# A change to a kernel

A Trainium2 kernel in raw Bass. Each change is traced through the code before it is run; then its result is given, and at the end why.

## The inputs

From the reference program:

~~~python
kernel_name = 'mk_prb_d1_jaxref_r8_8f213f'
~~~

The reference program's inputs, by name, type and shape:

~~~text
L0_attn_x: float32 [4, 1024, 128]
L0_attn_W_attn: float32 [384, 128]
L0_attn_W_proj: float32 [128, 128]
L0_attn_lora_attn_A: float32 [128, 64]
L0_attn_lora_attn_B: float32 [64, 384]
L0_attn_lora_proj_A: float32 [128, 64]
L0_attn_lora_proj_B: float32 [64, 128]
L0_attn_bn_gamma: float32 [384]
L0_attn_bn_beta: float32 [384]
L0_ffn_W_fc: float32 [512, 128]
L0_ffn_ln_w: float32 [512]
L0_ffn_ln_b: float32 [512]
L0_ffn_W_proj: float32 [128, 512]
~~~

## The kernel

This version passes the check below. Parts that the changes do not touch are left out, as marked.

~~~python
from contextlib import ExitStack
import concourse.bass as bass
from concourse import mybir
F32, F16, BF16 = mybir.dt.float32, mybir.dt.float16, mybir.dt.bfloat16
ALU = mybir.AluOpType
ACT = mybir.ActivationFunctionType
AXX = mybir.AxisListType.X
REDUCE_ABSMAX = bass.bass_isa.ReduceOp.absmax
P = 128
BATCH, T, C, R, H = 4, 1024, 128, 64, 512
TOKENS = BATCH * T
NT = TOKENS // P
GT = 4
NG = NT // GT
QT = T // P
HC = H // P
LN_EPS, BN_EPS, Q_EPS = 1e-5, 1e-5, 1e-6
XS = 16.0
MS = 16.0
ZS = 64.0
ES = 4096.0
SLOTS = 2
MASKED = -float(2 ** 36)
ORDER = [0, 2, 4, 6, 7, 5, 3, 1]
CHUNKS = [1 if i < GT else 2 for i in ORDER]
CHUNK0 = [sum(CHUNKS[:k]) for k in range(QT)]
BATCH_CHUNKS = sum(CHUNKS)
LN_BLOCKS = [(0, 4), (4, 8), (8, 16), (16, 24), (24, 32)]
LN_BLOCK_OF = [next(i for i, (a, b) in enumerate(LN_BLOCKS) if a <= GT * g < b) for g in range(NG)]
XN_SLOTS = 4
XT_BANKS = [5, 6]
ZT_BANKS = [2, 3, 5, 6]
W_FC, W_PF, W_QKV, W_QKVT, W_O, W_OT, W_COLS = 0, 512, 1024, 1408, 1792, 1920, 2048
N_COLS = 2 * HC + 6
L_AT, L_B, L_PAT, L_PB, L_END = 0, 128, 512, 640, 768
def block_kernel(nc, x_d, w_d, lora_d, out_d):
    x_v = x_d.rearrange("b (n p) c -> p (b n) c", p=P)
    out_v = out_d.rearrange("b (n p) c -> p (b n) c", p=P)
    with ExitStack() as ctx:
        def sb(name, shape, dt=F32):
            return ctx.enter_context(nc.sbuf_tensor(name, shape, dt))
        def sem(name):
            return ctx.enter_context(nc.semaphore(name))
        x_sb = sb("x_sb", [P, NT, C])
        w_sb = sb("w_sb", [P, W_COLS + N_COLS])
        lora_sb = sb("lora_sb", [R, L_END])
        ident = sb("ident", [P, P])
# ... lines 48 to 50 left out
        az = sb("az", [R, 3, 3 * C])
        neg_half = sb("neg_half", [P, 2 * GT])
# ... lines 53 to 61 left out
        table_in = sb("table_in", [P, 1])
        table_out = sb("table_out", [P, 2])
# ... lines 64 to 73 left out
        ffn_scale = sb("ffn_scale", [P, 2])
        wm = sb("wm", [P, 3, C])
        wmT = sb("wmT", [P, 3 * C])
        woT = sb("woT", [P, C])
        two_proj = sb("two_proj", [P, C])
        gram = sb("gram", [P, C + 1])
        bn_prod = sb("bn_prod", [P, C])
        bn = sb("bn", [P, 14, 3])
        wq_scaled = sb("wq_scaled", [P, C])
        wv_scaled = sb("wv_scaled", [P, C])
        bv_bc = sb("bv_bc", [P, P])
        amax = sb("amax", [P, 10])
        m_f = sb("m_f", [P, C + 1])
# ... lines 87 to 100 left out
        qT_hi = sb("qT_hi", [P, TOKENS], F16)
        qT_lo = sb("qT_lo", [P, TOKENS], F16)
        u_hi = sb("u_hi", [P, NT, C], F16)
# ... lines 104 to 112 left out
        banks = ctx.enter_context(nc.psum_tensor("banks", [P, 8, 512], F32))
# ... lines 114 to 117 left out
        wfc_in, w_in, lora_in = sem("wfc_in"), sem("w_in"), sem("lora_in")
        consts = sem("consts")
        dve_seq = sem("dve_seq")
        pool_seq = sem("pool_seq")
        wabs_done, thr_sum, table_ready = sem("wabs_done"), sem("thr_sum"), sem("table_ready")
        wq_fc_done, wq_pf_done = sem("wq_fc_done"), sem("wq_pf_done")
# ... lines 124 to 127 left out
        prep_mm, prep_wm, woT_done, two_mm, two_done = (
            sem("prep_mm"), sem("prep_wm"), sem("woT_done"), sem("two_mm"), sem("two_done"))
# ... lines 130 to 133 left out
        zT_done, zhi_done, zlo_done, f_done, fout_done, fadd_done = (
            sem("zT_done"), sem("zhi_done"), sem("zlo_done"), sem("f_done"), sem("fout_done"), sem("fadd_done"))
        gram_cp, bn_z, bn_arg, bn_pow, bn_w, m_mm = (
            sem("gram_cp"), sem("bn_z"), sem("bn_arg"), sem("bn_pow"), sem("bn_w"), sem("m_mm"))
        m_abs, m_all, m_split, bias_done = sem("m_abs"), sem("m_all"), sem("m_split"), sem("bias_done")
        q_mm, qhi_done, qlo_done = sem("q_mm"), sem("qhi_done"), sem("qlo_done")
        u_mm, uhi_done, ulo_done, badd_done = sem("u_mm"), sem("uhi_done"), sem("ulo_done"), sem("badd_done")
# ... lines 141 to 146 left out
        def wait(eng, semaphore, value):
            if not isinstance(value, int) or value > 0:
                eng.wait_ge(semaphore, value)
        class Sequence:
            def __init__(self, eng, semaphore):
                self.eng, self.semaphore, self.count = eng, semaphore, 0
            def mark(self, instruction):
                instruction.then_inc(self.semaphore, 1)
                self.count = self.count + 1
            def settle(self, running=0):
                self.eng.wait_ge(self.semaphore, self.count - running)
            def link(self, instruction):
                self.mark(instruction)
                self.settle()
        def tokens(n, k=1):
            return bass.ds(n * P, k * P)
        @block.sync
        def _(sp):
            for k, (first, end) in enumerate(LN_BLOCKS):
                if k == 3:
                    sp.dma_start(w_sb[:, W_FC:W_PF], w_d[:, W_FC:W_PF]).then_inc(wfc_in, 16)
                sp.dma_start(x_sb[:, first:end, :], x_v[:, first:end, :]).then_inc(x_in[k], 16)
            sp.dma_start(w_sb[:, W_PF:], w_d[:, W_PF:]).then_inc(w_in, 16)
            with sp.Fori(0, BATCH) as b:
                for k in range(QT):
                    row = bass.ds(QT * b + ORDER[k], 1)
                    sp.wait_ge(fin_done, QT * b + k + 1 + SLOTS)
                    sp.dma_start(out_v[:, row, :], x_sb[:, row, :]).then_inc(out_done, 16)
            sp.wait_ge(out_done, 16 * NT)
        @block.gpsimd
        def _(pool):
            seq = Sequence(pool, pool_seq)
            pool.sem_inc(fadd_done, SLOTS)
            nc.gpsimd.memset(table_in[:], 0.0).then_inc(table_ready, 1)
            seq.mark(nc.gpsimd.memset(neg_half[:], -0.5))
            seq.mark(nc.gpsimd.memset(ident[:], 0.0))
            seq.settle()
            nc.gpsimd.affine_select(out=ident[:], in_=ident[:], compare_op=ALU.not_equal, fill=1.0,
                                    base=0, pattern=[[-1, P]], channel_multiplier=1).then_inc(consts, 1)
            nc.gpsimd.memset(xn_ring[:, :, :, C:C + 1], 1.0).then_inc(consts, 1)
            nc.gpsimd.memset(ones[:], 1.0).then_inc(consts, 1)
            seq.mark(nc.gpsimd.memset(ident_bf[:], 0.0))
            seq.mark(nc.gpsimd.memset(mask_bf[:], 0.0))
            def ln_norm(k):
                first, end = LN_BLOCKS[k]
                block_tiles = slice(first, end)
                pool.wait_ge(ln_arg_done, k + 1)
                seq.link(nc.gpsimd.tensor_tensor(ln_r[:, block_tiles], ln_arg[:, block_tiles], neg_half[:, 0:end - first], ALU.pow))
                nc.gpsimd.tensor_tensor(ln_nb[:, block_tiles], ln_nmean[:, block_tiles], ln_r[:, block_tiles],
                                        ALU.mult).then_inc(ln_nb_done, 1)
                pool.wait_ge(ln_nb_done, k + 1)
                for g in range(first // GT, end // GT):
                    wait(pool, gram_done, g + 1 - XN_SLOTS)
                    n = GT * g + GT - 1
                    nc.gpsimd.tensor_scalar(xn_ring[:, g % XN_SLOTS, GT - 1, 0:C], x_sb[:, n, :], ln_r[:, n:n + 1],
                                            ln_nb[:, n:n + 1], ALU.mult, ALU.add).then_inc(xn_pool, 1)
            ln_norm(0)
            ln_norm(1)
            seq.mark(nc.gpsimd.memset(az[:], 0.0))
            ln_norm(2)
            ln_norm(3)
            ln_norm(4)
            def normalise(g, u):
                pool.wait_ge(farg_done, g + 1)
                seq.link(nc.gpsimd.tensor_tensor(f_r[:, u, 0, :], f_arg[:, u, 0, :], neg_half[:, 0:GT], ALU.pow))
                pool.wait_ge(fneg_done, 2 * (g + 1))
                nc.gpsimd.tensor_tensor(f_r[:, u, 1, :], f_r[:, u, 0, :], f_arg[:, u, 1, :], ALU.mult).then_inc(fr_done, 1)
                pool.wait_ge(fr_done, g + 1)
                for t in range(GT - 1):
                    nc.gpsimd.tensor_scalar(g_ring[:, u, t, :], g_ring[:, u, t, :], f_r[:, u, 0, t:t + 1],
                                            f_r[:, u, 1, t:t + 1], ALU.mult, ALU.add).then_inc(z_pool, 1)
            def f_add(g):
                pool.wait_ge(fout_done, g + 1)
                rows = x_sb[:, GT * g:GT * (g + 1), :].rearrange("p t c -> p (t c)")
                nc.gpsimd.tensor_tensor(rows, rows, f_out[:, g % 2, :], ALU.add).then_inc(fadd_done, 1)
            for g in range(NG):
                if g == 2:
                    pool.wait_ge(bn_arg, 1)
                    nc.gpsimd.tensor_tensor(bn[:, 5, :], bn[:, 4, :], neg_half[:, 0:3], ALU.pow).then_inc(bn_pow, 1)
                normalise(g, g % 2)
                if g == 0:
                    seq.settle()
                    pool.wait_ge(lora_in, 16)
                    for m in range(3):
                        spread = az[:, m, :].rearrange("r (i three) -> r i three", three=3)[:, :, m]
                        nc.gpsimd.tensor_copy(spread, lora_sb[:, L_AT:L_AT + C]).then_inc(consts, 1)
                    pool.wait_ge(lnw_red, 1)
                    nc.gpsimd.partition_all_reduce(lnw_abs[:, 1:2], lnw_abs[:, 0:1], P, REDUCE_ABSMAX).then_inc(lnw_all, 1)
                if g == 1:
                    pool.wait_ge(wq_pf_done, 1)
                    nc.gpsimd.tensor_copy(wq_pf32[:], wq_pf[:]).then_inc(pf32_done, 1)
                if g == 2:
                    nc.gpsimd.tensor_copy(lnb_bc[:], lnb_c.unsqueeze(2).broadcast_to([P, HC, P])).then_inc(lnb_done, 1)
                if g >= 3:
                    f_add(g - 3)
            f_add(NG - 3)
            pool.wait_ge(m_abs, 2)
            nc.gpsimd.partition_all_reduce(amax[:, 2:4], amax[:, 0:2], P, REDUCE_ABSMAX).then_inc(m_all, 1)
            nc.gpsimd.affine_select(out=ident_bf[:], in_=ident_bf[:], compare_op=ALU.not_equal, fill=1.0,
                                    base=0, pattern=[[-1, P]], channel_multiplier=1).then_inc(consts, 1)
            nc.gpsimd.affine_select(out=mask_bf[:], in_=mask_bf[:], compare_op=ALU.is_ge, fill=MASKED,
                                    base=0, pattern=[[-1, P]], channel_multiplier=1).then_inc(consts, 1)
            f_add(NG - 2)
            f_add(NG - 1)
            with pool.Fori(0, NG) as g:
                pool.wait_ge(fadd_done, g + 1 + SLOTS)
                pool.wait_ge(bias_done, GT)
                nc.gpsimd.tensor_tensor(x_sb[:, bass.ds(GT * g, GT), :], x_sb[:, bass.ds(GT * g, GT), :], bias4[:],
                                        ALU.add).then_inc(badd_done, 1)
            def exp_bias(b, k):
                n, par = QT * b + k, k % 2
                pool.wait_ge(max_done, n + 1)
                nc.gpsimd.tensor_tensor(nbias[:, par:par + 1], nmax[:, par:par + 1], amax[:, 8:9],
                                        ALU.mult).then_inc(nb_done, 1)
            def scale_sum(b, k):
                n, slot = QT * b + k, k % 4
                pool.wait_ge(exp_done, n + 1 + SLOTS)
                nc.gpsimd.tensor_tensor(rowsum_s[:, slot:slot + 1], rowsum[:, slot:slot + 1], amax[:, 7:8],
                                        ALU.mult).then_inc(sum_done, 1)
            exp_bias(0, 0)
            exp_bias(0, 1)
            def attend(b, last):
                for k in range(QT):
                    scale_sum(b, k)
                    if k + 2 < QT:
                        exp_bias(b, k + 2)
                    elif not last:
                        exp_bias(b + 1, k + 2 - QT)
# ... lines 275 to 278 left out
        def _(act):
            act.dma_start(lora_sb[:], lora_d[:, :]).then_inc(lora_in, 16)
            act.sem_inc(exp_done, SLOTS)
            act.wait_ge(table_ready, 1)
            nc.scalar.activation(table_out[:, 0:1], table_in[:], ACT.Gelu).then_inc(table_ready, 1)
            def weight_sum(k, col, arrived):
                act.wait_ge(arrived, 16)
                wait(act, wabs_done, k)
                nc.scalar.activation(abs_junk[:], w_sb[:, col:col + H], ACT.Abs, accum_out=wabs[:, k:k + 1]).then_inc(wabs_done, 1)
            def ln_norm(g):
                act.wait_ge(ln_nb_done, LN_BLOCK_OF[g] + 1)
                wait(act, gram_done, g + 1 - XN_SLOTS)
                for t in range(GT - 1):
                    n = GT * g + t
                    nc.scalar.activation(xn_ring[:, g % XN_SLOTS, t, 0:C], x_sb[:, n, :], ACT.Identity,
                                         bias=ln_nb[:, n:n + 1], scale=ln_r[:, n:n + 1]).then_inc(xn_act, 1)
            def x_hi(g):
                act.wait_ge(xT_done, g + 1)
                nc.scalar.activation(xT_hi[:, tokens(GT * g, GT)], banks[:, XT_BANKS[g % 2], :], ACT.Copy).then_inc(xhi_done, 1)
            def gelu(g, u, t):
                act.wait_ge(h_done, GT * g + t + 1)
                if t == 0:
                    wait(act, zT_done, HC * (g - 1))
                nc.scalar.activation(g_ring[:, u, t, :], banks[:, t % 2, :], ACT.Gelu, scale=1.0 / XS).then_inc(gelu_done, 1)
# ... lines 303 to 325 left out
            x_hi(7)
            def z_high(g, u):
                for c in range(HC):
                    act.wait_ge(zT_done, HC * g + c + 1)
                    if c == 0:
                        wait(act, f_done, g - 1)
                        act.wait_ge(lnw_done, 1)
                    nc.scalar.activation(z_hi[:, u, c, :], banks[:, ZT_BANKS[c], :], ACT.Copy,
                                         scale=lnw_s[:, c:c + 1]).then_inc(zhi_done, 1)
            def z_norm(g, u):
                act.wait_ge(fr_done, g + 1)
                nc.scalar.activation(g_ring[:, u, 3, :], g_ring[:, u, 3, :], ACT.Identity, bias=f_r[:, u, 1, 3:4],
                                     scale=f_r[:, u, 0, 3:4]).then_inc(z_act, 1)
            def f_scaled(g, u):
                act.wait_ge(f_done, g + 1)
                act.wait_ge(fadd_done, g - 1 + SLOTS)
                nc.scalar.activation(f_out[:, u, :], banks[:, 4, :], ACT.Copy, scale=ffn_scale[:, 0:1]).then_inc(fout_done, 1)
            def ffn_step(g, u):
                gelu(g, u, 0)
                gelu(g, u, 1)
                z_norm(g - 1, 1 - u)
                gelu(g, u, 2)
                gelu(g, u, 3)
                if not isinstance(g, int) or g >= 3:
                    f_scaled(g - 3, 1 - u)
                z_high(g - 1, 1 - u)
            z_norm(0, 0)
            act.wait_ge(prep_mm, 2)
            nc.scalar.activation(wmT[:], banks[:, 2, 0:3 * C], ACT.Copy).then_inc(prep_wm, 1)
            nc.scalar.activation(woT[:], banks[:, 3, 0:C], ACT.Copy).then_inc(woT_done, 1)
            gelu(1, 1, 2)
            gelu(1, 1, 3)
            act.wait_ge(prep_mm, 3)
            nc.scalar.activation(wm[:].rearrange("p j c -> p (j c)"), banks[:, 4, 0:3 * C], ACT.Copy).then_inc(prep_wm, 1)
            act.wait_ge(two_mm, 1)
            nc.scalar.activation(two_proj[:], banks[:, 3, 0:C], ACT.Copy).then_inc(two_done, 1)
            z_high(0, 0)
            ffn_step(2, 0)
            with act.Fori(1, 3) as p:
                ffn_step(2 * p + 1, 1)
                ffn_step(2 * p + 2, 0)
            ffn_step(7, 1)
            z_norm(7, 1)
            f_scaled(5, 1)
            act.wait_ge(m_abs, 2)
            for t in range(GT):
                nc.scalar.activation(bias4[:, t, :], banks[:, 7, 257:257 + C], ACT.Copy).then_inc(bias_done, 1)
            z_high(7, 1)
            nc.scalar.activation(table_out[:, 1:2], table_in[:], ACT.Exp).then_inc(table_ready, 1)
            f_scaled(6, 0)
            f_scaled(7, 1)
            act.wait_ge(m_split, 1)
            with act.Fori(0, NG // 2) as p:
                for u in range(2):
                    g = 2 * p + u
                    act.wait_ge(q_mm, g + 1)
                    nc.scalar.activation(qT_hi[:, tokens(GT * g, GT)], banks[:, 5 + 2 * u, :], ACT.Identity,
                                         bias=amax[:, 9:10]).then_inc(qhi_done, 1)
                    act.wait_ge(u_mm, g + 1)
                    nc.scalar.activation(u_hi[:, bass.ds(GT * g, GT), :], banks[:, 6 - 6 * u, :], ACT.Copy).then_inc(uhi_done, 1)
            def exps(b, k):
                n, par, slot, width = QT * b + k, k % 2, k % 4, P * (ORDER[k] + 1)
                act.wait_ge(nb_done, n + 1)
                transposed = CHUNK0[k - 1] if k else -CHUNKS[QT - 1]
                wait(act, eT_done, BATCH_CHUNKS * b + transposed + SLOTS)
                nc.scalar.activation(e_ring[:, par, 0:width],
                                     banks[:, 2 * par:2 * par + 2, :].rearrange("p a n -> p (a n)")[:, 0:width],
                                     ACT.Exp, bias=nbias[:, par:par + 1], scale=amax[:, 8:9],
                                     accum_out=rowsum[:, slot:slot + 1]).then_inc(exp_done, 1)
            def e_high(b, k):
                n, par, blocks = QT * b + k, k % 2, ORDER[k] + 1
                act.wait_ge(pv_done, n - 1 + SLOTS)
                for c in range(CHUNKS[k]):
                    j0, j1 = GT * c, min(GT * (c + 1), blocks)
                    act.wait_ge(eT_done, BATCH_CHUNKS * b + CHUNK0[k] + c + 1 + SLOTS)
                    nc.scalar.activation(eT_hi[:, par, j0:j1, :], banks[:, 5 + (CHUNK0[k] + c) % 2, 0:P * (j1 - j0)],
                                         ACT.Copy, scale=ES).then_inc(ehi_done, 1)
            exps(0, 0)
            exps(0, 1)
            e_high(0, 0)
            def attend(b, last):
                for k in range(QT):
                    if k + 1 < QT:
                        e_high(b, k + 1)
                    elif not last:
                        e_high(b + 1, 0)
                    if k + 2 < QT:
                        exps(b, k + 2)
                    elif not last:
                        exps(b + 1, k + 2 - QT)
# ... lines 416 to 419 left out
        def _(dve):
# ... lines 421 to 425 left out
            def ln_stats(n):
                nc.vector.bn_stats(ln_st[:, n, :], x_sb[:, n, :]).then_inc(ln_stats_done, 1)
# ... lines 428 to 447 left out
            def x_low(g):
                dve.wait_ge(xhi_done, g + 1)
                nc.vector.tensor_tensor(xT_lo[:, tokens(GT * g, GT)], banks[:, XT_BANKS[g % 2], :],
                                        xT_hi[:, tokens(GT * g, GT)], ALU.subtract).then_inc(xlo_done, 1)
# ... lines 452 to 456 left out
            def quantise(k, src, dst):
                seq.link(nc.vector.tensor_scalar(below[:], src, thr[:, 2 * k + 1:2 * k + 2], None, ALU.is_lt))
                return nc.vector.scalar_tensor_tensor(dst, src, thr[:, 2 * k:2 * k + 1], below[:], ALU.is_gt, ALU.subtract)
# ... lines 460 to 467 left out
            def negate(g, u, at):
                nc.vector.tensor_scalar(f_arg[:, u, 1, at], f_mv[:, u, at, 0], -1.0, None, ALU.mult).then_inc(fneg_done, 1)
            def f_stats(g, u):
                for t in range(GT):
                    dve.wait_ge(gelu_done, GT * g + t + 1)
                    if t == GT - 1:
                        seq.settle()
                    seq.mark(nc.vector.bn_stats(fst[:, u, t, :], g_ring[:, u, t, :]))
                for t in range(GT - 1):
                    seq.mark(nc.vector.bn_aggr(f_mv[:, u, t, :], fst[:, u, t, :]))
                seq.settle()
                negate(g, u, slice(0, GT - 1))
                seq.mark(nc.vector.bn_aggr(f_mv[:, u, GT - 1, :], fst[:, u, GT - 1, :]))
                seq.settle()
                negate(g, u, slice(GT - 1, GT))
                nc.vector.tensor_scalar(f_arg[:, u, 0, :], f_mv[:, u, :, 1], LN_EPS, None, ALU.add).then_inc(farg_done, 1)
            F_STATS = 2 * GT
# ... lines 485 to 489 left out
            threshold(0)
            quantise(0, w_sb[:, W_FC:W_FC + H], wq_fc[:]).then_inc(wq_fc_done, 1)
            x_low(2)
            ln_block(4, (3,))
            threshold(1)
            quantise(1, w_sb[:, W_PF:W_PF + H], wq_pf[:].rearrange("p k c -> p (k c)")).then_inc(wq_pf_done, 1)
            x_low(4)
            nc.vector.tensor_reduce(lnw_abs[:, 0:1], lnw_c, axis=AXX, op=ALU.max,
                                    apply_absolute_value=True).then_inc(lnw_red, 1)
            f_stats(0, 0)
            x_low(5)
            x_low(6)
            x_low(7)
            dve.wait_ge(gram_done, NG)
            nc.vector.tensor_copy(gram[:], banks[:, 7, 0:C + 1]).then_inc(gram_cp, 1)
            def z_low(g, u):
                wait(dve, f_done, g - 1)
                for c in range(HC):
                    dve.wait_ge(zhi_done, HC * g + c + 1)
                    nc.vector.scalar_tensor_tensor(z_lo[:, u, c, :], banks[:, ZT_BANKS[c], :], lnw_s[:, c:c + 1],
                                                   z_hi[:, u, c, :], ALU.mult, ALU.subtract).then_inc(zlo_done, 1)
            f_stats(1, 1)
            dve.wait_ge(lnw_all, 1)
            seq.link(nc.vector.tensor_scalar(ffn_scale[:, 0:1], lnw_abs[:, 1:2], 1.0 / ZS, 1e-30, ALU.mult, ALU.max))
            seq.link(nc.vector.reciprocal(ffn_scale[:, 1:2], ffn_scale[:, 0:1]))
            nc.vector.tensor_scalar(lnw_s[:], lnw_c, ffn_scale[:, 1:2], None, ALU.mult).then_inc(lnw_done, 1)
            z_low(0, 0)
            dve.wait_ge(bn_z, 1)
            dve.wait_ge(prep_wm, 2)
            zb = banks[:, 7, 0:3 * (C + 1)].rearrange("p (j c) -> p j c", j=3)
            for j in range(3):
                seq.link(nc.vector.tensor_tensor_reduce(out=bn_prod[:], in0=zb[:, j, 0:C], in1=wm[:, j, :], scale=1.0, scalar=0.0,
                                                        op0=ALU.mult, op1=ALU.add, accum_out=bn[:, 0, j:j + 1]))
            seq.link(nc.vector.tensor_scalar(bn[:, 1, :], zb[:, :, C], 1.0 / (XS * TOKENS), None, ALU.mult))
            seq.link(nc.vector.tensor_tensor(bn[:, 2, :], bn[:, 1, :], bn[:, 1, :], ALU.mult))
            seq.link(nc.vector.scalar_tensor_tensor(bn[:, 3, :], bn[:, 0, :], 1.0 / (XS * XS * TOKENS), bn[:, 2, :],
                                                    ALU.mult, ALU.subtract))
            nc.vector.tensor_scalar(bn[:, 4, :], bn[:, 3, :], 0.0, BN_EPS, ALU.max, ALU.add).then_inc(bn_arg, 1)
            f_stats(2, 0)
            z_low(1, 1)
            dve.wait_ge(bn_pow, 1)
            seq.link(nc.vector.tensor_tensor(bn[:, 6, :], gamma_c, bn[:, 5, :], ALU.mult))
            seq.link(nc.vector.tensor_tensor(bn[:, 7, :], bn[:, 1, :], bn[:, 6, :], ALU.mult))
            seq.link(nc.vector.tensor_tensor(bn[:, 8, :], beta_c, bn[:, 7, :], ALU.subtract))
            seq.mark(nc.vector.tensor_tensor(bn[:, 9, 0:1], bn[:, 6, 0:1], bn[:, 6, 1:2], ALU.mult))
            nc.vector.tensor_tensor(bn[:, 10, 0:1], bn[:, 8, 0:1], bn[:, 6, 1:2], ALU.mult).then_inc(bn_w, 1)
            nc.vector.tensor_scalar(wv_scaled[:], wm[:, 2, :], bn[:, 6, 2:3], None, ALU.mult).then_inc(bn_w, 1)
            nc.vector.tensor_copy(bv_bc[:], bn[:, 8, 2:3].broadcast_to([P, P])).then_inc(bn_w, 1)
            seq.settle()
            nc.vector.tensor_scalar(wq_scaled[:], wm[:, 0, :], bn[:, 9, 0:1], None, ALU.mult).then_inc(bn_w, 1)
            start = seq.count
            with dve.Fori(1, 3) as p:
# ... lines 542 to 551 left out
            seq.settle()
            nc.vector.tensor_reduce(amax[:, 0:1], m_f[:], axis=AXX, op=ALU.max, apply_absolute_value=True).then_inc(m_abs, 1)
            nc.vector.tensor_reduce(amax[:, 1:2], u_f[:], axis=AXX, op=ALU.max, apply_absolute_value=True).then_inc(m_abs, 1)
            z_low(6, 0)
            dve.wait_ge(m_all, 1)
# ... lines 557 to 570 left out
            seq.link(nc.vector.tensor_tensor(m_lo[:], m_f[:, 0:C], m_hi[:], ALU.subtract))
            nc.vector.tensor_tensor(u_lo_w[:], u_f[:], u_hi_w[:], ALU.subtract).then_inc(m_split, 1)
            z_low(7, 1)
            with dve.Fori(0, NG // 2) as p:
                for u in range(2):
                    g = 2 * p + u
                    dve.wait_ge(qhi_done, g + 1)
                    nc.vector.scalar_tensor_tensor(qT_lo[:, tokens(GT * g, GT)], banks[:, 5 + 2 * u, :], amax[:, 9:10],
                                                   qT_hi[:, tokens(GT * g, GT)], ALU.add, ALU.subtract).then_inc(qlo_done, 1)
                    dve.wait_ge(uhi_done, g + 1)
                    nc.vector.tensor_tensor(u_lo[:, bass.ds(GT * g, GT), :],
                                            banks[:, 6 - 6 * u, :].rearrange("p (t c) -> p t c", t=GT),
                                            u_hi[:, bass.ds(GT * g, GT), :], ALU.subtract).then_inc(ulo_done, 1)
            def row_max(b, k):
                n, par = QT * b + k, k % 2
                dve.wait_ge(s_done, n + 1)
                nc.vector.tensor_reduce(
                    nmax[:, par:par + 1],
                    banks[:, 2 * par:2 * par + 2, :].rearrange("p a n -> p (a n)")[:, 0:P * (ORDER[k] + 1)],
                    axis=AXX, op=ALU.max, negate=True).then_inc(max_done, 1)
            def e_low(b, k):
                n, par = QT * b + k, k % 2
                dve.wait_ge(pv_done, n - 1 + SLOTS)
                for c in range(CHUNKS[k]):
                    j0, j1 = GT * c, min(GT * (c + 1), ORDER[k] + 1)
# ... lines 596 to 600 left out
            def row_inverse(b, k):
                n, slot = QT * b + k, k % 4
                dve.wait_ge(sum_done, n + 1)
                seq.mark(nc.vector.reciprocal(rinv[:, slot:slot + 1], rowsum_s[:, slot:slot + 1]))
            def finish(b, k):
                n, slot = QT * b + k, k % 4
                seq.settle()
                dve.wait_ge(pv_done, n + 1 + SLOTS)
                dve.wait_ge(badd_done, 2 * (b + 1))
                row = x_sb[:, bass.ds(QT * b + ORDER[k], 1), :].rearrange("p o c -> p (o c)")
# ... lines 611 to 615 left out
            def attend(b, last):
                for k in range(QT):
                    row_inverse(b, k)
                    if k + 2 < QT:
                        row_max(b, k + 2)
                    elif not last:
                        row_max(b + 1, k + 2 - QT)
                    if k + 1 < QT:
                        e_low(b, k + 1)
                    elif not last:
                        e_low(b + 1, 0)
                    finish(b, k)
# ... lines 628 to 634 left out
        def _(pe):
# ... lines 636 to 638 left out
            def ln_products(g):
                slot = g % XN_SLOTS
                pe.wait_ge(xn_act, (GT - 1) * (g + 1))
                pe.wait_ge(xn_pool, g + 1)
                wait(pe, xlo_done, g - 1)
                for t in range(GT):
                    last = nc.tensor.transpose(banks[:, XT_BANKS[g % 2], tokens(t)], xn_ring[:, slot, t, 0:C], ident[:])
                last.then_inc(xT_done, 1)
                for t in range(GT):
                    last = mm(banks[:, 7, 0:C + 1], xn_ring[:, slot, t, 0:C], xn_ring[:, slot, t, :],
                              start=(g == 0 and t == 0), stop=(g == NG - 1 and t == GT - 1))
                last.then_inc(gram_done, 1)
            def ffn_up(g, tiles):
                for t in tiles:
                    n = GT * g + t
                    wait(pe, gelu_done, n - 1)
                    if t in (0, 2):
                        pe.wait_ge(xlo_done, g + 1)
                    mm(banks[:, t % 2, :], xT_hi[:, tokens(n)], wq_fc[:], start=True, stop=False)
                    mm(banks[:, t % 2, :], xT_lo[:, tokens(n)], wq_fc[:], start=False, stop=True).then_inc(h_done, 1)
            pe.wait_ge(consts, 3)
            ln_products(0)
            ln_products(1)
            ln_products(2)
            pe.wait_ge(wabs_done, 1)
            mm(banks[:, 4, 0:1], ones[:], wabs[:, 0:1], start=True, stop=True).then_inc(thr_sum, 1)
            ln_products(3)
            ln_products(4)
            pe.wait_ge(wabs_done, 2)
            pe.wait_ge(wq_fc_done, 1)
            mm(banks[:, 4, 0:1], ones[:], wabs[:, 1:2], start=True, stop=True).then_inc(thr_sum, 1)
            ffn_up(0, (0, 1))
            ln_products(5)
            ffn_up(0, (2, 3))
            ln_products(6)
            ffn_up(1, (0, 1))
            ln_products(7)
            pe.wait_ge(w_in, 16)
            pe.wait_ge(lora_in, 16)
            pe.wait_ge(consts, 6)
            for m in range(3):
                mm(banks[:, 2, 0:3 * C], lora_sb[:, L_B + C * m:L_B + C * (m + 1)], az[:, m, :], start=(m == 0), stop=False)
            mm(banks[:, 2, 0:3 * C], ident[:], w_sb[:, W_QKVT:W_QKVT + 3 * C], start=False, stop=True).then_inc(prep_mm, 1)
            mm(banks[:, 3, 0:C], lora_sb[:, L_PB:L_PB + C], lora_sb[:, L_PAT:L_PAT + C], start=True, stop=False)
            mm(banks[:, 3, 0:C], ident[:], w_sb[:, W_OT:W_OT + C], start=False, stop=True).then_inc(prep_mm, 1)
            ffn_up(1, (2, 3))
            pe.wait_ge(prep_wm, 1)
            pe.wait_ge(wq_pf_done, 1)
            for j in range(3):
                last = nc.tensor.transpose(banks[:, 4, tokens(j)], wmT[:, tokens(j)], ident[:])
            last.then_inc(prep_mm, 1)
            pe.wait_ge(woT_done, 1)
            mm(banks[:, 3, 0:C], w_sb[:, W_O:W_O + C], woT[:], start=True, stop=True).then_inc(two_mm, 1)
            pe.wait_ge(gram_cp, 1)
            for j in range(3):
                last = mm(banks[:, 7, (C + 1) * j:(C + 1) * (j + 1)], wmT[:, C * j:C * (j + 1)], gram[:], start=True, stop=True)
            last.then_inc(bn_z, 1)
            def z_transposes(g, u):
                pe.wait_ge(z_pool, 3 * (g + 1))
                pe.wait_ge(z_act, g + 1)
                for c in range(HC):
                    wait(pe, zlo_done, HC * (g - 1) + c + 1)
                    for t in range(GT):
                        last = nc.tensor.transpose(banks[:, ZT_BANKS[c], tokens(t)], g_ring[:, u, t, tokens(c)], ident[:])
                    last.then_inc(zT_done, 1)
            def ffn_down(g, u):
                pe.wait_ge(zlo_done, HC * (g + 1))
                wait(pe, fout_done, g)
                for t in range(GT):
                    for c in range(HC):
                        mm(banks[:, 4, tokens(t)], z_hi[:, u, c, tokens(t)], wq_pf[:, c, :], start=(c == 0), stop=False)
                        last = mm(banks[:, 4, tokens(t)], z_lo[:, u, c, tokens(t)], wq_pf[:, c, :],
                                  start=False, stop=(c == HC - 1))
                last.then_inc(f_done, 1)
            def ffn_step(g, u):
                ffn_up(g, (2, 3))
                z_transposes(g - 1, 1 - u)
                ffn_up(g + 1, (0, 1))
                ffn_down(g - 2, u)
            pe.wait_ge(xlo_done, NG)
            pe.wait_ge(two_done, 1)
            pe.wait_ge(prep_wm, 2)
            z_transposes(0, 0)
            ffn_up(2, (0, 1))
            ffn_step(2, 0)
            with pe.Fori(1, 3) as p:
                ffn_step(2 * p + 1, 1)
                ffn_step(2 * p + 2, 0)
            ffn_up(7, (2, 3))
            pe.wait_ge(bn_w, 4)
            pe.wait_ge(pf32_done, 1)
            pe.wait_ge(lnb_done, 1)
            mm(banks[:, 7, 0:C], wq_scaled[:], wm[:, 1, :], start=True, stop=True)
            mm(banks[:, 7, C:C + 1], wm[:, 1, :], bn[:, 10, 0:1], start=True, stop=True)
            mm(banks[:, 7, C + 1:2 * C + 1], wv_scaled[:], two_proj[:], start=True, stop=True)
            mm(banks[:, 7, 257:257 + C], bv_bc[:], two_proj[:], start=True, stop=False)
            for c in range(HC):
                last = mm(banks[:, 7, 257:257 + C], lnb_bc[:, c, :], wq_pf32[:, c, :], start=False, stop=(c == HC - 1))
            last.then_inc(m_mm, 1)
            z_transposes(6, 0)
            ffn_down(5, 1)
            z_transposes(7, 1)
            ffn_down(6, 0)
            ffn_down(7, 1)
            pe.wait_ge(m_split, 1)
            pe.wait_ge(bias_done, GT)
            with pe.Fori(0, NG // 2) as p:
                for u in range(2):
                    g = 2 * p + u
                    xs = tokens(GT * g, GT)
                    q_bank = banks[:, 5 + 2 * u, :]
                    pe.wait_ge(qlo_done, g - 1 + SLOTS)
                    pe.wait_ge(ulo_done, g - 1 + SLOTS)
                    mm(q_bank, m_hi[:], xT_hi[:, xs], start=True, stop=False)
                    mm(q_bank, m_hi[:], xT_lo[:, xs], start=False, stop=False)
                    mm(q_bank, m_lo[:], xT_hi[:, xs], start=False, stop=True).then_inc(q_mm, 1)
                    for t in range(GT):
                        n, to = GT * g + t, banks[:, 6 - 6 * u, tokens(t)]
                        mm(to, xT_hi[:, tokens(n)], u_hi_w[:], start=True, stop=False)
                        mm(to, xT_hi[:, tokens(n)], u_lo_w[:], start=False, stop=False)
                        last = mm(to, xT_lo[:, tokens(n)], u_hi_w[:], start=False, stop=True)
                    last.then_inc(u_mm, 1)
            pe.wait_ge(qlo_done, NG + SLOTS)
            pe.wait_ge(ulo_done, NG + SLOTS)
            def scores(b, k):
                n, par, width = QT * b + k, k % 2, P * (ORDER[k] + 1)
                pe.wait_ge(exp_done, n - 1 + SLOTS)
                for c in range(CHUNKS[k]):
                    lo, hi = 512 * c, min(512 * (c + 1), width)
                    to, keys = banks[:, 2 * par + c, 0:hi - lo], bass.ds(T * b + lo, hi - lo)
                    query = tokens(QT * b + ORDER[k])
                    diagonal = c == CHUNKS[k] - 1
                    mm(to, qT_hi[:, query], xT_hi[:, keys], start=True, stop=False)
                    mm(to, qT_hi[:, query], xT_lo[:, keys], start=False, stop=False)
                    last = mm(to, qT_lo[:, query], xT_hi[:, keys], start=False, stop=not diagonal)
                    if diagonal:
                        last = mm(banks[:, 2 * par + c, hi - lo - P:hi - lo], ident_bf[:], mask_bf[:], start=False, stop=True)
                last.then_inc(s_done, 1)
            def transpose_probs(b, k):
                n, par = QT * b + k, k % 2
                pe.wait_ge(exp_done, n + 1 + SLOTS)
                for c in range(CHUNKS[k]):
                    chunk = CHUNK0[k] + c
                    pe.wait_ge(elo_done, BATCH_CHUNKS * b + chunk - 1 + SLOTS)
                    for j in range(GT * c, min(GT * (c + 1), ORDER[k] + 1)):
                        last = nc.tensor.transpose(banks[:, 5 + chunk % 2, tokens(j - GT * c)], e_ring[:, par, tokens(j)],
                                                   ident[:])
                    last.then_inc(eT_done, 1)
            def attend_values(b, k):
                n, par, blocks = QT * b + k, k % 2, ORDER[k] + 1
                pe.wait_ge(elo_done, BATCH_CHUNKS * b + CHUNK0[k] + CHUNKS[k] + SLOTS)
                pe.wait_ge(fin_done, n - 1 + SLOTS)
                to = banks[:, 4 + 3 * par, 0:C]
                for j in range(blocks):
# ... lines 793 to 796 left out
                    last = mm(to, eT_lo[:, par, j, :], vh, start=False, stop=(j == blocks - 1))
                last.then_inc(pv_done, 1)
            pe.wait_ge(consts, 8)
            scores(0, 0)
            scores(0, 1)
            transpose_probs(0, 0)
            def attend(b, last):
                for k in range(QT):
                    if k + 2 < QT:
                        scores(b, k + 2)
                    elif not last:
                        scores(b + 1, k + 2 - QT)
                    if k + 1 < QT:
                        transpose_probs(b, k + 1)
                    elif not last:
                        transpose_probs(b + 1, 0)
                    attend_values(b, k)
# ... lines 814 to 816 left out
def kernel(L0_attn_x, L0_attn_W_attn, L0_attn_W_proj, L0_attn_lora_attn_A, L0_attn_lora_attn_B, L0_attn_lora_proj_A,
# ... lines 818 to 821 left out
    def rows_to_partitions(a):
        return a.reshape(-1, P, a.shape[-1]).transpose(1, 0, 2).reshape(P, -1)
# ... lines 824 to 834 left out
    ins = [nc.dram_tensor(n, v.shape, mybir.dt.from_np(v.dtype), kind="ExternalInput").ap() for n, v in arrays.items()]
    out = nc.dram_tensor("out_dram", a["x"].shape, F32, kind="ExternalOutput").ap()
# ... lines 837 to 840 left out
~~~

## The check

Each version is built for the chip and then run in the instruction-level simulator with its race detector on. The run must end, and the outputs must be finite and agree with the reference within bounds. A version can fail by a data race, a semaphore race, a deadlock, NaN or inf, wrong values, a read of memory that it has not written, or a refusal by the build. The simulator fills memory that was never written with NaN and refuses most reads of bytes that still belong to an earlier tile. The race detector takes semaphore waits and drains, with what follows from them, as order. Queue order serves between TensorE's matmuls and transposes, except in the row-tile case below; on another engine it does not order a compute instruction's write after an earlier compute instruction's read, whatever the distance. It also counts as data races, when nothing orders them, two engines on one PSUM bank and 32-partition quadrant, reads included; two matmuls from different row tiles of one tiling mode into one bank and quadrant; and two Pool instructions in which different Q7 cores both read or both write the same 16 partitions, the cores being counted from each operand's start partition. A wait on an engine's compute instruction covers its earlier compute instructions. Most reads of SBUF or PSUM bytes last written under another tensor's name are refused, padding included.

## Change 1, to the kernel above

~~~diff
--- before.py
+++ after.py
@@ -30,6 +30,8 @@
 XN_SLOTS = 4
 XT_BANKS = [5, 6]
 ZT_BANKS = [2, 3, 5, 6]
+Q_BANKS, U_BANKS = [0, 1], [7, 2]
+WARM_UP = 10
 W_FC, W_PF, W_QKV, W_QKVT, W_O, W_OT, W_COLS = 0, 512, 1024, 1408, 1792, 1920, 2048
 N_COLS = 2 * HC + 6
 L_AT, L_B, L_PAT, L_PB, L_END = 0, 128, 512, 640, 768
@@ -77,7 +79,7 @@
         woT = sb("woT", [P, C])
         two_proj = sb("two_proj", [P, C])
         gram = sb("gram", [P, C + 1])
-        bn_prod = sb("bn_prod", [P, C])
+        bn_prod = sb("bn_prod", [P, 3, C])
         bn = sb("bn", [P, 14, 3])
         wq_scaled = sb("wq_scaled", [P, C])
         wv_scaled = sb("wv_scaled", [P, C])
@@ -204,6 +206,11 @@
             ln_norm(1)
             seq.mark(nc.gpsimd.memset(az[:], 0.0))
             ln_norm(2)
+            seq.settle()
+            pool.wait_ge(lora_in, 16)
+            for m in range(3):
+                spread = az[:, m, :].rearrange("r (i three) -> r i three", three=3)[:, :, m]
+                nc.gpsimd.tensor_copy(spread, lora_sb[:, L_AT:L_AT + C]).then_inc(consts, 1)
             ln_norm(3)
             ln_norm(4)
             def normalise(g, u):
@@ -220,39 +227,37 @@
                 rows = x_sb[:, GT * g:GT * (g + 1), :].rearrange("p t c -> p (t c)")
                 nc.gpsimd.tensor_tensor(rows, rows, f_out[:, g % 2, :], ALU.add).then_inc(fadd_done, 1)
             for g in range(NG):
-                if g == 2:
-                    pool.wait_ge(bn_arg, 1)
-                    nc.gpsimd.tensor_tensor(bn[:, 5, :], bn[:, 4, :], neg_half[:, 0:3], ALU.pow).then_inc(bn_pow, 1)
                 normalise(g, g % 2)
                 if g == 0:
-                    seq.settle()
-                    pool.wait_ge(lora_in, 16)
-                    for m in range(3):
-                        spread = az[:, m, :].rearrange("r (i three) -> r i three", three=3)[:, :, m]
-                        nc.gpsimd.tensor_copy(spread, lora_sb[:, L_AT:L_AT + C]).then_inc(consts, 1)
                     pool.wait_ge(lnw_red, 1)
                     nc.gpsimd.partition_all_reduce(lnw_abs[:, 1:2], lnw_abs[:, 0:1], P, REDUCE_ABSMAX).then_inc(lnw_all, 1)
                 if g == 1:
                     pool.wait_ge(wq_pf_done, 1)
                     nc.gpsimd.tensor_copy(wq_pf32[:], wq_pf[:]).then_inc(pf32_done, 1)
                 if g == 2:
+                    pool.wait_ge(bn_arg, 1)
+                    nc.gpsimd.tensor_tensor(bn[:, 5, :], bn[:, 4, :], neg_half[:, 0:3], ALU.pow).then_inc(bn_pow, 1)
                     nc.gpsimd.tensor_copy(lnb_bc[:], lnb_c.unsqueeze(2).broadcast_to([P, HC, P])).then_inc(lnb_done, 1)
                 if g >= 3:
                     f_add(g - 3)
-            f_add(NG - 3)
             pool.wait_ge(m_abs, 2)
             nc.gpsimd.partition_all_reduce(amax[:, 2:4], amax[:, 0:2], P, REDUCE_ABSMAX).then_inc(m_all, 1)
+            f_add(NG - 3)
             nc.gpsimd.affine_select(out=ident_bf[:], in_=ident_bf[:], compare_op=ALU.not_equal, fill=1.0,
                                     base=0, pattern=[[-1, P]], channel_multiplier=1).then_inc(consts, 1)
             nc.gpsimd.affine_select(out=mask_bf[:], in_=mask_bf[:], compare_op=ALU.is_ge, fill=MASKED,
                                     base=0, pattern=[[-1, P]], channel_multiplier=1).then_inc(consts, 1)
-            f_add(NG - 2)
-            f_add(NG - 1)
-            with pool.Fori(0, NG) as g:
+            def bias_add(g):
                 pool.wait_ge(fadd_done, g + 1 + SLOTS)
                 pool.wait_ge(bias_done, GT)
                 nc.gpsimd.tensor_tensor(x_sb[:, bass.ds(GT * g, GT), :], x_sb[:, bass.ds(GT * g, GT), :], bias4[:],
                                         ALU.add).then_inc(badd_done, 1)
+            with pool.Fori(0, NG - 2) as g:
+                bias_add(g)
+            f_add(NG - 2)
+            f_add(NG - 1)
+            bias_add(NG - 2)
+            bias_add(NG - 1)
             def exp_bias(b, k):
                 n, par = QT * b + k, k % 2
                 pool.wait_ge(max_done, n + 1)
@@ -351,15 +356,15 @@
                 z_high(g - 1, 1 - u)
             z_norm(0, 0)
             act.wait_ge(prep_mm, 2)
-            nc.scalar.activation(wmT[:], banks[:, 2, 0:3 * C], ACT.Copy).then_inc(prep_wm, 1)
-            nc.scalar.activation(woT[:], banks[:, 3, 0:C], ACT.Copy).then_inc(woT_done, 1)
+            nc.scalar.activation(wmT[:], banks[:, 4, 0:3 * C], ACT.Copy).then_inc(prep_wm, 1)
+            nc.scalar.activation(woT[:], banks[:, 4, 3 * C:4 * C], ACT.Copy).then_inc(woT_done, 1)
             gelu(1, 1, 2)
             gelu(1, 1, 3)
+            z_high(0, 0)
             act.wait_ge(prep_mm, 3)
-            nc.scalar.activation(wm[:].rearrange("p j c -> p (j c)"), banks[:, 4, 0:3 * C], ACT.Copy).then_inc(prep_wm, 1)
             act.wait_ge(two_mm, 1)
-            nc.scalar.activation(two_proj[:], banks[:, 3, 0:C], ACT.Copy).then_inc(two_done, 1)
-            z_high(0, 0)
+            nc.scalar.activation(wm[:].rearrange("p j c -> p (j c)"), banks[:, 7, 0:3 * C], ACT.Copy).then_inc(prep_wm, 1)
+            nc.scalar.activation(two_proj[:], banks[:, 7, 3 * C:4 * C], ACT.Copy).then_inc(two_done, 1)
             ffn_step(2, 0)
             with act.Fori(1, 3) as p:
                 ffn_step(2 * p + 1, 1)
@@ -370,19 +375,23 @@
             act.wait_ge(m_abs, 2)
             for t in range(GT):
                 nc.scalar.activation(bias4[:, t, :], banks[:, 7, 257:257 + C], ACT.Copy).then_inc(bias_done, 1)
+            nc.scalar.activation(table_out[:, 1:2], table_in[:], ACT.Exp).then_inc(table_ready, 1)
             z_high(7, 1)
-            nc.scalar.activation(table_out[:, 1:2], table_in[:], ACT.Exp).then_inc(table_ready, 1)
-            f_scaled(6, 0)
-            f_scaled(7, 1)
-            act.wait_ge(m_split, 1)
-            with act.Fori(0, NG // 2) as p:
+            def q_u_high(p):
                 for u in range(2):
                     g = 2 * p + u
                     act.wait_ge(q_mm, g + 1)
-                    nc.scalar.activation(qT_hi[:, tokens(GT * g, GT)], banks[:, 5 + 2 * u, :], ACT.Identity,
+                    nc.scalar.activation(qT_hi[:, tokens(GT * g, GT)], banks[:, Q_BANKS[u], :], ACT.Identity,
                                          bias=amax[:, 9:10]).then_inc(qhi_done, 1)
                     act.wait_ge(u_mm, g + 1)
-                    nc.scalar.activation(u_hi[:, bass.ds(GT * g, GT), :], banks[:, 6 - 6 * u, :], ACT.Copy).then_inc(uhi_done, 1)
+                    nc.scalar.activation(u_hi[:, bass.ds(GT * g, GT), :], banks[:, U_BANKS[u], :], ACT.Copy).then_inc(uhi_done, 1)
+            act.wait_ge(m_split, 1)
+            with act.Fori(0, 2) as p:
+                q_u_high(p)
+            f_scaled(6, 0)
+            f_scaled(7, 1)
+            with act.Fori(2, NG // 2) as p:
+                q_u_high(p)
             def exps(b, k):
                 n, par, slot, width = QT * b + k, k % 2, k % 4, P * (ORDER[k] + 1)
                 act.wait_ge(nb_done, n + 1)
@@ -514,18 +523,18 @@
             seq.link(nc.vector.reciprocal(ffn_scale[:, 1:2], ffn_scale[:, 0:1]))
             nc.vector.tensor_scalar(lnw_s[:], lnw_c, ffn_scale[:, 1:2], None, ALU.mult).then_inc(lnw_done, 1)
             z_low(0, 0)
+            f_stats(2, 0)
             dve.wait_ge(bn_z, 1)
             dve.wait_ge(prep_wm, 2)
-            zb = banks[:, 7, 0:3 * (C + 1)].rearrange("p (j c) -> p j c", j=3)
+            zb = banks[:, 4, 0:3 * (C + 1)].rearrange("p (j c) -> p j c", j=3)
             for j in range(3):
-                seq.link(nc.vector.tensor_tensor_reduce(out=bn_prod[:], in0=zb[:, j, 0:C], in1=wm[:, j, :], scale=1.0, scalar=0.0,
+                seq.mark(nc.vector.tensor_tensor_reduce(out=bn_prod[:, j, :], in0=zb[:, j, 0:C], in1=wm[:, j, :], scale=1.0, scalar=0.0,
                                                         op0=ALU.mult, op1=ALU.add, accum_out=bn[:, 0, j:j + 1]))
             seq.link(nc.vector.tensor_scalar(bn[:, 1, :], zb[:, :, C], 1.0 / (XS * TOKENS), None, ALU.mult))
             seq.link(nc.vector.tensor_tensor(bn[:, 2, :], bn[:, 1, :], bn[:, 1, :], ALU.mult))
             seq.link(nc.vector.scalar_tensor_tensor(bn[:, 3, :], bn[:, 0, :], 1.0 / (XS * XS * TOKENS), bn[:, 2, :],
                                                     ALU.mult, ALU.subtract))
             nc.vector.tensor_scalar(bn[:, 4, :], bn[:, 3, :], 0.0, BN_EPS, ALU.max, ALU.add).then_inc(bn_arg, 1)
-            f_stats(2, 0)
             z_low(1, 1)
             dve.wait_ge(bn_pow, 1)
             seq.link(nc.vector.tensor_tensor(bn[:, 6, :], gamma_c, bn[:, 5, :], ALU.mult))
@@ -575,11 +584,11 @@
                 for u in range(2):
                     g = 2 * p + u
                     dve.wait_ge(qhi_done, g + 1)
-                    nc.vector.scalar_tensor_tensor(qT_lo[:, tokens(GT * g, GT)], banks[:, 5 + 2 * u, :], amax[:, 9:10],
+                    nc.vector.scalar_tensor_tensor(qT_lo[:, tokens(GT * g, GT)], banks[:, Q_BANKS[u], :], amax[:, 9:10],
                                                    qT_hi[:, tokens(GT * g, GT)], ALU.add, ALU.subtract).then_inc(qlo_done, 1)
                     dve.wait_ge(uhi_done, g + 1)
                     nc.vector.tensor_tensor(u_lo[:, bass.ds(GT * g, GT), :],
-                                            banks[:, 6 - 6 * u, :].rearrange("p (t c) -> p t c", t=GT),
+                                            banks[:, U_BANKS[u], :].rearrange("p (t c) -> p t c", t=GT),
                                             u_hi[:, bass.ds(GT * g, GT), :], ALU.subtract).then_inc(ulo_done, 1)
             def row_max(b, k):
                 n, par = QT * b + k, k % 2
@@ -656,6 +665,9 @@
                         pe.wait_ge(xlo_done, g + 1)
                     mm(banks[:, t % 2, :], xT_hi[:, tokens(n)], wq_fc[:], start=True, stop=False)
                     mm(banks[:, t % 2, :], xT_lo[:, tokens(n)], wq_fc[:], start=False, stop=True).then_inc(h_done, 1)
+            pe.wait_ge(consts, 1)
+            for _ in range(WARM_UP):
+                mm(banks[:, 0, 0:P], ident[:], ident[:], start=True, stop=True)
             pe.wait_ge(consts, 3)
             ln_products(0)
             ln_products(1)
@@ -673,26 +685,16 @@
             ln_products(6)
             ffn_up(1, (0, 1))
             ln_products(7)
+            ffn_up(1, (2, 3))
             pe.wait_ge(w_in, 16)
             pe.wait_ge(lora_in, 16)
             pe.wait_ge(consts, 6)
+            pe.wait_ge(wq_pf_done, 1)
             for m in range(3):
-                mm(banks[:, 2, 0:3 * C], lora_sb[:, L_B + C * m:L_B + C * (m + 1)], az[:, m, :], start=(m == 0), stop=False)
-            mm(banks[:, 2, 0:3 * C], ident[:], w_sb[:, W_QKVT:W_QKVT + 3 * C], start=False, stop=True).then_inc(prep_mm, 1)
-            mm(banks[:, 3, 0:C], lora_sb[:, L_PB:L_PB + C], lora_sb[:, L_PAT:L_PAT + C], start=True, stop=False)
-            mm(banks[:, 3, 0:C], ident[:], w_sb[:, W_OT:W_OT + C], start=False, stop=True).then_inc(prep_mm, 1)
-            ffn_up(1, (2, 3))
-            pe.wait_ge(prep_wm, 1)
-            pe.wait_ge(wq_pf_done, 1)
-            for j in range(3):
-                last = nc.tensor.transpose(banks[:, 4, tokens(j)], wmT[:, tokens(j)], ident[:])
-            last.then_inc(prep_mm, 1)
-            pe.wait_ge(woT_done, 1)
-            mm(banks[:, 3, 0:C], w_sb[:, W_O:W_O + C], woT[:], start=True, stop=True).then_inc(two_mm, 1)
-            pe.wait_ge(gram_cp, 1)
-            for j in range(3):
-                last = mm(banks[:, 7, (C + 1) * j:(C + 1) * (j + 1)], wmT[:, C * j:C * (j + 1)], gram[:], start=True, stop=True)
-            last.then_inc(bn_z, 1)
+                mm(banks[:, 4, 0:3 * C], lora_sb[:, L_B + C * m:L_B + C * (m + 1)], az[:, m, :], start=(m == 0), stop=False)
+            mm(banks[:, 4, 0:3 * C], ident[:], w_sb[:, W_QKVT:W_QKVT + 3 * C], start=False, stop=True).then_inc(prep_mm, 1)
+            mm(banks[:, 4, 3 * C:4 * C], lora_sb[:, L_PB:L_PB + C], lora_sb[:, L_PAT:L_PAT + C], start=True, stop=False)
+            mm(banks[:, 4, 3 * C:4 * C], ident[:], w_sb[:, W_OT:W_OT + C], start=False, stop=True).then_inc(prep_mm, 1)
             def z_transposes(g, u):
                 pe.wait_ge(z_pool, 3 * (g + 1))
                 pe.wait_ge(z_act, g + 1)
@@ -716,16 +718,29 @@
                 ffn_up(g + 1, (0, 1))
                 ffn_down(g - 2, u)
             pe.wait_ge(xlo_done, NG)
-            pe.wait_ge(two_done, 1)
-            pe.wait_ge(prep_wm, 2)
             z_transposes(0, 0)
             ffn_up(2, (0, 1))
-            ffn_step(2, 0)
+            pe.wait_ge(prep_wm, 1)
+            pe.wait_ge(gram_cp, 1)
+            for j in range(3):
+                last = nc.tensor.transpose(banks[:, 7, tokens(j)], wmT[:, tokens(j)], ident[:])
+            last.then_inc(prep_mm, 1)
+            pe.wait_ge(woT_done, 1)
+            mm(banks[:, 7, 3 * C:4 * C], w_sb[:, W_O:W_O + C], woT[:], start=True, stop=True).then_inc(two_mm, 1)
+            for j in range(3):
+                last = mm(banks[:, 4, (C + 1) * j:(C + 1) * (j + 1)], wmT[:, C * j:C * (j + 1)], gram[:], start=True, stop=True)
+            last.then_inc(bn_z, 1)
+            ffn_up(2, (2, 3))
+            z_transposes(1, 1)
+            ffn_up(3, (0, 1))
+            pe.wait_ge(bn_arg, 1)
+            ffn_down(0, 0)
             with pe.Fori(1, 3) as p:
                 ffn_step(2 * p + 1, 1)
                 ffn_step(2 * p + 2, 0)
             ffn_up(7, (2, 3))
             pe.wait_ge(bn_w, 4)
+            pe.wait_ge(two_done, 1)
             pe.wait_ge(pf32_done, 1)
             pe.wait_ge(lnb_done, 1)
             mm(banks[:, 7, 0:C], wq_scaled[:], wm[:, 1, :], start=True, stop=True)
@@ -738,26 +753,32 @@
             z_transposes(6, 0)
             ffn_down(5, 1)
             z_transposes(7, 1)
-            ffn_down(6, 0)
-            ffn_down(7, 1)
-            pe.wait_ge(m_split, 1)
-            pe.wait_ge(bias_done, GT)
-            with pe.Fori(0, NG // 2) as p:
+            def q_u(p):
                 for u in range(2):
                     g = 2 * p + u
                     xs = tokens(GT * g, GT)
-                    q_bank = banks[:, 5 + 2 * u, :]
+                    q_bank = banks[:, Q_BANKS[u], :]
                     pe.wait_ge(qlo_done, g - 1 + SLOTS)
-                    pe.wait_ge(ulo_done, g - 1 + SLOTS)
                     mm(q_bank, m_hi[:], xT_hi[:, xs], start=True, stop=False)
                     mm(q_bank, m_hi[:], xT_lo[:, xs], start=False, stop=False)
                     mm(q_bank, m_lo[:], xT_hi[:, xs], start=False, stop=True).then_inc(q_mm, 1)
+                    pe.wait_ge(ulo_done, g - 1 + SLOTS)
+                    if u == 1:
+                        pe.wait_ge(zlo_done, HC * (NG - 1) + 1)
                     for t in range(GT):
-                        n, to = GT * g + t, banks[:, 6 - 6 * u, tokens(t)]
+                        n, to = GT * g + t, banks[:, U_BANKS[u], tokens(t)]
                         mm(to, xT_hi[:, tokens(n)], u_hi_w[:], start=True, stop=False)
                         mm(to, xT_hi[:, tokens(n)], u_lo_w[:], start=False, stop=False)
                         last = mm(to, xT_lo[:, tokens(n)], u_hi_w[:], start=False, stop=True)
                     last.then_inc(u_mm, 1)
+            pe.wait_ge(m_split, 1)
+            pe.wait_ge(bias_done, GT)
+            with pe.Fori(0, 2) as p:
+                q_u(p)
+            ffn_down(6, 0)
+            ffn_down(7, 1)
+            with pe.Fori(2, NG // 2) as p:
+                q_u(p)
             pe.wait_ge(qlo_done, NG + SLOTS)
             pe.wait_ge(ulo_done, NG + SLOTS)
             def scores(b, k):
@@ -800,6 +821,7 @@
             scores(0, 0)
             scores(0, 1)
             transpose_probs(0, 0)
+            pe.wait_ge(fout_done, NG)
             def attend(b, last):
                 for k in range(QT):
                     if k + 2 < QT:
~~~

### Trace

1. The diff, hunk by hunk.
   - Constants: Q_BANKS [0, 1], U_BANKS [7, 2], WARM_UP 10. `bn_prod` becomes [P, 3, C].
   - Pool: the `az` copies (consts 4 to 6) move after `ln_norm(2)`. The `bn_pow` step moves after `normalise(2)`. The `m_abs` reduce goes ahead of `f_add(5)`. The bias adds are split 0..5, then 6 and 7.
   - ACT: wmT and woT are read from bank 4, wm and two_proj from bank 7. `z_high(0, 0)` moves up and the Exp table load moves. `q_u_high` is split around `f_scaled(6)` and `f_scaled(7)`.
   - DVE: `f_stats(2, 0)` precedes the bn block, zb is in bank 4, and three links become marks. The q/u banks are changed.
   - PE: warm-up matmuls in bank 0, prep in bank 4, transposes and two_proj in bank 7, z in bank 4. A `bn_arg` wait stands before `ffn_down(0, 0)`. `q_u` is split around `ffn_down(6)` and `ffn_down(7)`, and a `fout_done` wait is added.

2. Warm-up. Does `pe.wait_ge(consts, 1)` guarantee ident? The first consts increment is on the ident `affine_select`, after a settle on its memset. The next increments come from later Pool instructions on the same queue, which the Trainium skill calls strict FIFO, and a wait on one covers its earlier ones. Value 1 therefore means ident is written. Bank 0 is next written by `ffn_up` with start=True, also on PE. The warm-up result is never read.

3. `az`. The memset is marked, then `seq.settle()` precedes the copies, and `lora_in` 16 comes from ACT's first instruction. The copies bring consts to 6, which PE awaits; the two later selects still give 7 and 8. The copies run before `ln_norm(3)`, whose `gram_done` waits need ln_products(0) and (1) only. No cycle arises.

4. Prep in bank 4. Who used it last? The thr_sum products, read by threshold (its body is left out). `pe.wait_ge(wq_pf_done, 1)` now precedes prep, and quantise(1) needs the thresholds first, so DVE is past that call. Group 0:384 starts at m=0 and stops with the ident product. Group 384:512 then starts; per the Trainium skill's PSUM page that clears bits across the bank but not data, and the first group is finished. 4*C = 512 columns fit one bank. ACT reads after `prep_mm` 2.

5. Bank 7 and bank 4 again. PE waits `prep_wm` 1 and `gram_cp` 1, so wmT exists and DVE has copied gram out of bank 7. Transposes fill 0:384, then `woT_done`, then two_proj fills 384:512. The z products go to bank 4, columns 0:387. ACT's last bank 4 read is woT, covered by `woT_done`. ACT reads bank 7 only after `prep_mm` 3 and `two_mm` 1, when PE is writing banks 4, 0 and 1, and then 2, 3, 5 and 6. Bank 7 is next written by the M products, after `two_done` 1, which follows both reads. That wait also covers wm. The removed waits before `z_transposes(0, 0)` protected banks 3 and 4; prep no longer uses bank 3, and bank 4 has the `bn_arg` wait before `ffn_down(0, 0)`; banks 5 and 6 keep `xlo_done` NG.

6. DVE bn block. Three `tensor_tensor_reduce` instructions run with no wait between them. Each writes its own `bn_prod[:, j, :]` and `bn[:, 0, j]`, with PSUM and SBUF inputs, so only one PSUM tensor input each. The link on row 1 settles all earlier marks before `bn[:, 0, :]` is read. The last zb read precedes `bn_arg`, and PE waits for it before `ffn_down(0, 0)` overwrites bank 4. The mark count is unchanged, so `start` is unchanged too. The growth of 1024 bytes per partition is small.

7. Deadlock at g = 0 to 2? PE: prep, `z_transposes(0, 0)`, `ffn_up(2, (0, 1))`, which needs gelu_done 7 and 8.
   - ACT does gelu(1, 1, 2) and (1, 1, 3) after woT, needing h_done 7 and 8; `ffn_up(1, (2, 3))` now precedes prep. That one needs gelu_done 5 and 6. The part of ACT holding those gelus is left out, but z_norm(0, 0) and all later work stand after it and the printed order goes from 7.
   - ACT `z_high(0, 0)` needs zT 1..4 and lnw_done. DVE reaches lnw_done after `f_stats(1, 1)` (gelu_done 8) and lnw_all from Pool at g=0.
   - PE then issues the transposes, two_proj and z, so ACT passes `prep_mm` 3 and `two_mm`, and does gelu 9, 10, z_norm(1), gelu 11, 12. `ffn_up(2, (2, 3))` needs gelu_done 9 and 10.
   - `z_transposes(1, 1)` needs z_pool 6, z_act 2 and zlo_done 1..4; z_low(0, 0) precedes `f_stats(2, 0)`. `ffn_up(3, (0, 1))` needs gelu_done 11 and 12.
   - DVE then finishes `f_stats(2, 0)` and the bn block, raising `bn_arg`. Nothing there awaits ffn_down.
   - Pool's normalise(2) needs farg_done 3, now given before `bn_arg`, so its new order matches. DVE's `bn_pow` wait follows z_low(1, 1), whose z_high needs f_done 0 only.

8. Does `f_stats(2, 0)` overwrite f_arg slot 0 too early? gelu_done 9 follows z_norm(0, 0) on ACT, which waited `fr_done` 1, after Pool's reads. The chain is ordered; g_ring slot 0 is guarded by zT_done 4.

9. Pool tail. `m_abs` comes from DVE after `m_mm`, which PE issues before `ffn_down(5)`, so it does not need `f_add(5)`. ACT's `f_scaled(5)` waits fadd_done 6: two initial plus f_add(0..3), all earlier. The bias loop's last trip, g=5, waits 8 = 2 + 6, met by f_add(5). `bias_done` comes from ACT before any q work. f_add(6) waits fout_done 7, and bias_add(7) waits 10 = 2 + 8. Counts agree.

10. q_u first trips. PE waits `m_split` and `bias_done`; the latter covers ACT's gelus in banks 0 and 1 and bias4 reads of bank 7, the former DVE's earlier bank 7 reads. g=0: banks 0 and 7. g=1: banks 1 and 2, with `zlo_done` >= 29, which is z_low(7) c=0, itself after z_high(7) c=0 read bank 2. z_low(7, 1) needs f_done 6, given by `ffn_down(5, 1)` earlier. g=2 rewrites banks 0 and 7: the waits are 3, that is the two-slot offset plus one low part. DVE's initial increment is not printed, yet the same formula remains.
    PE and ACT both do trips p=0, 1, then ffn 6 and 7. `ffn_down(7)` needs fout_done 7 from f_scaled(6), which ACT reaches once q_mm and u_mm are 4. `f_scaled(7)` needs fadd_done 8, Pool's f_add(5), ahead of any later Pool wait. Trips 2 and 3 follow on both. Operands z_hi and z_lo for g=6 and 7 have no later writer.

11. Attention entry. Scores use banks 0 to 3 after `qlo_done` and `ulo_done` full counts, which cover Q and U banks and, on DVE, z_low(7) of bank 3. Bank 4 is covered by `fout_done` NG. Bank 7's last reader is u_lo. attend_values is partly left out; its bank expression is printed.

12. No suspicion survived. The riskiest new access is `q_u` writing bank 2 while z(7) is being drained, closed by `pe.wait_ge(zlo_done, HC * (NG - 1) + 1)`; next is the z product in bank 4, closed by `pe.wait_ge(bn_arg, 1)`. The forecast is that the version will pass, with remaining doubt in the lines not printed.

Verdict before the run: it passes the check (chance of passing: 88 in 100).

### Result

The version passed the check.

## Why change 1 passed

A near version failed with a data race:

~~~text
PsumBankConflict: PSUM bank conflict (core 0): Activation READ(banks) and the earlier PE WRITE(banks) both use PSUM bank 7, partitions 0-31, and nothing orders them: the earlier instruction is PE instruction #122 and engine Activation is only synchronized with PE instructions through #121.
Prior Instruction I-1945 :  PE Matmult wait:S[woT_done]>=1 out=[dt.float32@banks_set+3968:[[4096, 128], [1, 128]]] in=[dt.float32@woT_set:[[128, 128], [1, 128]], dt.float32@w_sb_set+1792:[[2062, 128], [1, 128]]] start_tensor_calc=True stop_tensor_calc=True tile_size=(128, 128) tile_position=(0, 0)  update:S[two_mm]++1
[cut]
~~~

From that version to this one:

~~~diff
--- before.py
+++ after.py
@@ -363,6 +363,6 @@
             z_high(0, 0)
             act.wait_ge(prep_mm, 3)
+            act.wait_ge(two_mm, 1)
             nc.scalar.activation(wm[:].rearrange("p j c -> p (j c)"), banks[:, 7, 0:3 * C], ACT.Copy).then_inc(prep_wm, 1)
-            act.wait_ge(two_mm, 1)
             nc.scalar.activation(two_proj[:], banks[:, 7, 3 * C:4 * C], ACT.Copy).then_inc(two_done, 1)
             ffn_step(2, 0)
~~~

The easiest place to break was the new packing of bank 7. PE writes the three `wmT` transposes to columns 0:384 (`prep_mm` 3), then the two_proj product to `banks[:, 7, 3 * C:4 * C]` (`two_mm` 1). ACT's copy into `wm` reads only columns 0:384, yet those share a bank and quadrants with the product.

The near version waited only for `prep_mm` 3 before that copy. Its message pairs ACT's bank 7 read with PE instruction #122, the product that increments `two_mm`, and says ACT was synchronized only through #121. So the producer of the copied columns was covered and the next write to the same bank was not. The message names the read only by engine and bank; that it is the `wm` copy is likely, since moving `act.wait_ge(two_mm, 1)` ahead of that copy is the only difference.

The rule comes from the message and the PSUM page: order by bank and quadrant, because disjoint columns still collide. In the kernel before the change, `wm` was read from bank 4 and the product went to bank 3, so `prep_mm` 3 sufficed. After `two_mm` 1, PE writes banks 4, 0, 1 and then 2, 3, 5, 6. Bank 7 is next written by the M products, after `pe.wait_ge(two_done, 1)`, whose increment follows both ACT reads.

The trace in hindsight. The forecast was right. Step 5 decided it: it has ACT read bank 7 "only after `prep_mm` 3 and `two_mm` 1" and closes the next write with `two_done` 1. The last step ranked bank 2 and the z product as riskiest and left this read out, though step 5 had closed it. Step 4 rested partly on the left-out body of threshold, step 7 on left-out ACT lines, and step 10 on the unprinted initial increment of `qlo_done` and `ulo_done` and on left-out DVE reads of bank 7. The pass settles those doubts for the simulator; it settles nothing about the chip.

To carry over. When a change packs two PE products that were in different PSUM banks into one, in the same quadrants, check that every read of the first also waits for the second, or that the second waits for that read, even where the columns are disjoint. The wait on the read's own producer does not cover the later write.
